# K rotary step in cross-attention made full-height on Pool, block-diagonal K built by ScalarE, with engine schedules reordered

A Trainium2 kernel in raw Bass, reviewed for correctness before it was run.

## The reference

~~~python
import numpy as np
import jax
import jax.numpy as jnp
def _softmax(x, axis=-1):
    return jax.nn.softmax(x, axis=axis)
def _gelu(x):
    return jax.nn.gelu(x, approximate=True)
def _silu(x):
    return jax.nn.silu(x)
def _sigmoid(x):
    return jax.nn.sigmoid(x)
def _layernorm(x, axis=-1, eps=1e-05):
    m = jnp.mean(x, axis=axis, keepdims=True)
    v = jnp.var(x, axis=axis, keepdims=True)
    return (x - m) / jnp.sqrt(v + eps)
def _scatter_add(tgt, idx, src, axis=0):
    return tgt.at[idx].add(src)
def _segment_sum(src, seg, n):
    return jax.ops.segment_sum(src, seg, n)
kernel_name = 'mk_decoder_postln_d1_seqx_r8_723cc0'
def setup_inputs(seed: int=0):
    np.random.seed(seed)
    _w = jnp.asarray
    def _rec_inputs():
        import jax
        import jax.numpy as jnp
        _rk = jax.random.key(seed)
        x = -0.0003929 + 0.9999 * jax.random.normal(jax.random.fold_in(_rk, 1), (4, 256, 512), jnp.float32)
        _lenS = 256 - jax.random.randint(jax.random.fold_in(_rk, 7), (4,), 0, max(1, 256 // 4) + 1, jnp.int32)
        _lenS2 = 64 - jax.random.randint(jax.random.fold_in(_rk, 8), (4,), 0, max(1, 64 // 4) + 1, jnp.int32)
        _ctx_4096P = jax.random.normal(jax.random.fold_in(_rk, 11), (4, 16, 512), jnp.float32)
        _ctx_4096c = jax.random.dirichlet(jax.random.fold_in(_rk, 511), 0.3 * jnp.ones((16,), jnp.float32), (4, 64))
        _ctx_4096t = jnp.einsum('bsk,bkd->bsd', _ctx_4096c, _ctx_4096P)
        _ctx_4096t = _ctx_4096t * jax.lax.rsqrt(jnp.mean(jnp.square(_ctx_4096t)) + 1e-12) * 0.953939
        ctx_4096 = 2.81802e-05 + 1.00001 * (_ctx_4096t + 0.3 * jax.random.normal(jax.random.fold_in(_rk, 611), (4, 64, 512), jnp.float32))
        _validS = jnp.arange(256)[None, :] < _lenS[:, None]
        _validS2 = jnp.arange(64)[None, :] < _lenS2[:, None]
        _causal = jnp.tril(jnp.ones((256, 256), dtype=bool))
        mask_BxSxS2_ff0 = jnp.where(jnp.ones((4, 256, 64), dtype=bool), 0.0, -1000000000.0).astype(jnp.float32)
        return (x, ctx_4096, mask_BxSxS2_ff0)
    x, ctx_4096, mask_BxSxS2_ff0 = _rec_inputs()
    def _L0_attn_setup():
        import math
        import jax, jax.numpy as jnp
        import numpy as np
        IN_F, OUT_F, HID = (512, 512, 512)
        WINDOW, STRIPES = (6, 3)
        def make_sparse_mask(n_in=IN_F, n_out=OUT_F, window=WINDOW, stripes=STRIPES):
            m = np.zeros((n_in, n_out), dtype=np.float32)
            stride = int(math.sqrt(n_in))
            for k in range(stripes):
                ps = stride * k
                for i in range(0, n_in, window):
                    m[ps + i:ps + i + window, i:i + window] = 1.0
            mb = m.astype(bool)
            return jnp.asarray((mb | mb.T).astype(np.float32))
        key = jax.random.key(seed)
        k1, k2, k3, k4 = jax.random.split(key, 4)
        scale = 1.0 / math.sqrt(IN_F)
        x = jax.random.normal(k1, (8, 96, IN_F), dtype=jnp.float32)
        w1 = jax.random.normal(k2, (HID, IN_F), dtype=jnp.float32) * scale
        w2 = jax.random.normal(k3, (OUT_F, HID), dtype=jnp.float32) * scale
        b2 = jax.random.normal(k4, (OUT_F,), dtype=jnp.float32) * scale
        return {'x': x, 'w1': w1, 'w2': w2, 'b2': b2, 'sparse_mask': make_sparse_mask()}
    _L0_attn_all = _L0_attn_setup()
    _L0_attn_in = {k: v for k, v in _L0_attn_all.items() if k in ('w1', 'w2', 'b2', 'sparse_mask')}
    del _L0_attn_all
    def _L0_xattn_setup():
        import jax, jax.numpy as jnp
        import numpy as np
        B, S, D = (4, 128, 512)
        HQ, HKV, DK, DV = (32, 8, 128, 128)
        def apply_rope(x, positions):
            d = x.shape[-1]
            inv_freq = 1.0 / 10000.0 ** (jnp.arange(0, d, 2, dtype=jnp.float32) / d)
            ang = positions.astype(jnp.float32)[:, None] * inv_freq[None, :]
            cos = jnp.cos(ang)[None, None]
            sin = jnp.sin(ang)[None, None]
            x1, x2 = (x[..., :d // 2], x[..., d // 2:])
            return jnp.concatenate([x1 * cos - x2 * sin, x2 * cos + x1 * sin], axis=-1)
        key = jax.random.key(seed)
        ks = jax.random.split(key, 8)
        return {'query': jax.random.normal(ks[0], (B, S, D), jnp.float32), 'key': jax.random.normal(ks[1], (B, S, D), jnp.float32), 'value': jax.random.normal(ks[2], (B, S, D), jnp.float32), 'mask': jnp.zeros((B, S, S), jnp.float32), 'wq': jax.random.normal(ks[3], (D, HQ * DK), jnp.float32) * 0.02, 'wk': jax.random.normal(ks[4], (D, HKV * DK), jnp.float32) * 0.02, 'wv': jax.random.normal(ks[5], (D, HKV * DV), jnp.float32) * 0.02, 'wo': jax.random.normal(ks[6], (HQ * DV, D), jnp.float32) * 0.02, 'curr_seq_pos': 0}
    _L0_xattn_all = _L0_xattn_setup()
    _L0_xattn_in = {k: v for k, v in _L0_xattn_all.items() if k in ('wq', 'wk', 'wv', 'wo')}
    del _L0_xattn_all
    def _L0_ffn_setup():
        import jax, jax.numpy as jnp
        import numpy as np
        IMAGE_START_POS = 34
        Q_START = IMAGE_START_POS + 72 + 1
        Q_END = -1
        LORA_ALPHA = 32
        LORA_RANK = 16
        SCALING = LORA_ALPHA / LORA_RANK
        key = jax.random.key(seed)
        ks = jax.random.split(key, 7)
        B_, S, D, O, E, R = (4, 256, 512, 512, 8, LORA_RANK)
        s = 0.02
        return {'x': jax.random.normal(ks[0], (B_, S, D), jnp.float32), 'W': jax.random.normal(ks[1], (O, D), jnp.float32) * s, 'b': jax.random.normal(ks[2], (O,), jnp.float32) * s, 'A': jax.random.normal(ks[3], (E, R, D), jnp.float32) * s, 'B': jax.random.normal(ks[4], (E, O, R), jnp.float32) * s, 'router_W': jax.random.normal(ks[5], (E, D), jnp.float32) * s, 'router_b': jax.random.normal(ks[6], (E,), jnp.float32) * s}
    _L0_ffn_all = _L0_ffn_setup()
    _L0_ffn_in = {k: v for k, v in _L0_ffn_all.items() if k in ('W', 'b', 'A', 'B', 'router_W', 'router_b')}
    del _L0_ffn_all
    return {'x': x, 'ctx_4096': ctx_4096, 'mask_BxSxS2_ff0': mask_BxSxS2_ff0, 'L0_attn_w1': _L0_attn_in['w1'], 'L0_attn_w2': _L0_attn_in['w2'], 'L0_attn_b2': _L0_attn_in['b2'], 'L0_attn_sparse_mask': _L0_attn_in['sparse_mask'], 'L0_xattn_wq': _L0_xattn_in['wq'], 'L0_xattn_wk': _L0_xattn_in['wk'], 'L0_xattn_wv': _L0_xattn_in['wv'], 'L0_xattn_wo': _L0_xattn_in['wo'], 'L0_ffn_W': _L0_ffn_in['W'], 'L0_ffn_b': _L0_ffn_in['b'], 'L0_ffn_A': _L0_ffn_in['A'], 'L0_ffn_B': _L0_ffn_in['B'], 'L0_ffn_router_W': _L0_ffn_in['router_W'], 'L0_ffn_router_b': _L0_ffn_in['router_b']}
def reference(x, ctx_4096, mask_BxSxS2_ff0, L0_attn_w1, L0_attn_w2, L0_attn_b2, L0_attn_sparse_mask, L0_xattn_wq, L0_xattn_wk, L0_xattn_wv, L0_xattn_wo, L0_ffn_W, L0_ffn_b, L0_ffn_A, L0_ffn_B, L0_ffn_router_W, L0_ffn_router_b):
    import jax
    import jax.numpy as jnp
    def _L0_attn_ref(x, w1, w2, b2, sparse_mask):
        import math
        import jax, jax.numpy as jnp
        import numpy as np
        IN_F, OUT_F, HID = (512, 512, 512)
        WINDOW, STRIPES = (6, 3)
        def make_sparse_mask(n_in=IN_F, n_out=OUT_F, window=WINDOW, stripes=STRIPES):
            m = np.zeros((n_in, n_out), dtype=np.float32)
            stride = int(math.sqrt(n_in))
            for k in range(stripes):
                ps = stride * k
                for i in range(0, n_in, window):
                    m[ps + i:ps + i + window, i:i + window] = 1.0
            mb = m.astype(bool)
            return jnp.asarray((mb | mb.T).astype(np.float32))
        attn = jnp.einsum('ds,td->st', w1, w2) * sparse_mask
        y = jnp.einsum('bds,st->bdt', x, attn) + b2
        return jax.nn.gelu(y, approximate=False)
    def _L0_xattn_ref(query, key, value, mask, wq, wk, wv, wo, curr_seq_pos):
        import jax, jax.numpy as jnp
        import numpy as np
        B, S, D = (4, 128, 512)
        HQ, HKV, DK, DV = (32, 8, 128, 128)
        def apply_rope(x, positions):
            d = x.shape[-1]
            inv_freq = 1.0 / 10000.0 ** (jnp.arange(0, d, 2, dtype=jnp.float32) / d)
            ang = positions.astype(jnp.float32)[:, None] * inv_freq[None, :]
            cos = jnp.cos(ang)[None, None]
            sin = jnp.sin(ang)[None, None]
            x1, x2 = (x[..., :d // 2], x[..., d // 2:])
            return jnp.concatenate([x1 * cos - x2 * sin, x2 * cos + x1 * sin], axis=-1)
        bs, sq, _ = query.shape
        sk = key.shape[1]
        n_groups = HQ // HKV
        q = (query @ wq).reshape(bs, sq, HQ, DK).transpose(0, 2, 1, 3)
        k = (key @ wk).reshape(bs, sk, HKV, DK)
        v = (value @ wv).reshape(bs, sk, HKV, DV)
        k = jnp.repeat(k, n_groups, axis=2).transpose(0, 2, 1, 3)
        v = jnp.repeat(v, n_groups, axis=2).transpose(0, 2, 1, 3)
        scale = jnp.sqrt(jnp.float32(DK))
        pos = curr_seq_pos + jnp.arange(sq)
        q = apply_rope(q, pos)
        k = apply_rope(k, curr_seq_pos + jnp.arange(sk))
        scores = jnp.einsum('bhqd,bhkd->bhqk', q, k) / scale
        m = jax.lax.dynamic_slice(mask, (0, curr_seq_pos, 0), (bs, sq, sk))
        attn = jax.nn.softmax(scores + m[:, None, :, :], axis=-1)
        out = jnp.einsum('bhqk,bhkd->bhqd', attn, v)
        out = out.transpose(0, 2, 1, 3).reshape(bs, sq, HQ * DV)
        return out @ wo
    def _L0_ffn_ref(x, W, b, A, B, router_W, router_b):
        import jax, jax.numpy as jnp
        import numpy as np
        IMAGE_START_POS = 34
        Q_START = IMAGE_START_POS + 72 + 1
        Q_END = -1
        LORA_ALPHA = 32
        LORA_RANK = 16
        SCALING = LORA_ALPHA / LORA_RANK
        x_q = x[:, Q_START:Q_END, :]
        q = x_q.mean(axis=1)
        logits = q @ router_W.T + router_b
        routing = jax.nn.softmax(logits, axis=-1)
        base = x @ W.T + b
        t = jnp.einsum('bsd,erd->bser', x, A)
        lora = jnp.einsum('bser,eor,be->bso', t, B, routing) * SCALING
        return base + lora
    x = _layernorm(x + _L0_attn_ref(x, L0_attn_w1, L0_attn_w2, L0_attn_b2, L0_attn_sparse_mask), axis=-1)
    x = _layernorm(x + _L0_xattn_ref(x, ctx_4096, ctx_4096, mask_BxSxS2_ff0, L0_xattn_wq, L0_xattn_wk, L0_xattn_wv, L0_xattn_wo, 0), axis=-1)
    x = _layernorm(x + _L0_ffn_ref(x, L0_ffn_W, L0_ffn_b, L0_ffn_A, L0_ffn_B, L0_ffn_router_W, L0_ffn_router_b), axis=-1)
    return x
_drawn_inputs = setup_inputs
def setup_inputs(seed=0):
    import zlib
    import numpy as np
    out = dict(_drawn_inputs(seed))
    spreads = {}
    factors = {'L0_attn_b2': 2.768,
     'L0_xattn_wq': 3.007,
     'L0_xattn_wk': 3.011,
     'L0_ffn_b': 3.228,
     'L0_ffn_router_W': 21.442,
     'L0_ffn_router_b': 200.0}
    for name, (base, spread) in spreads.items():
        noise = np.random.default_rng([zlib.crc32(name.encode()), seed]).standard_normal(out[name].shape)
        drawn = base * np.exp(spread * noise) if base else spread * noise
        out[name] = jnp.asarray(drawn.astype(out[name].dtype))
    for name, factor in factors.items():
        out[name] = (out[name] * factor).astype(out[name].dtype)
    return out
~~~

## The kernel before

This version failed with a data race:

~~~text
RaceCondition: Serialization hazard (Pool instruction with Q7 core 4 reading SBUF partitions 64-79 then Pool instruction with Q7 core 0 reading SBUF partitions 64-79): the earlier instruction is Pool instruction #62 and engine Pool is only synchronized with Pool instructions through #59 when the current instruction issues; two Q7 cores both reading, or both writing, the same 16 SBUF partitions at the same time can corrupt data and hang the Pool engine (seen on trn2 hardware). Make the Pool engine wait for the earlier instruction's completion before it issues the current one.
Earlier instruction:
I-3247 :  PL TensorTensor wait:S[wkv_hi]>=2 out=[dt.float32r@KVl_set+512:[[1024, 128], [1, 512]]] in=[dt.float32@KVr_set+512:[[1024, 128], [1, 512]], dt.float32@KVh_set+512:[[1024, 128], [1, 512]]] op=AluOpType.subtract  update:S[wkv_lo]++1
Current instruction:
I-3252 :  PL TensorTensor out=[dt.float32@KBD_set+65728:[[1024, 64], [256, 4], [1, 64]]] in=[dt.float32@KC_set+16384:[[256, 64], [1, 256]], dt.float32@KSW_set+16384:[[256, 64], [1, 256]]] op=AluOpType.add  update:S[k_add]++1
~~~

Parts that the change does not touch are left out, as marked.

~~~python
from contextlib import ExitStack
import math
import numpy as np
import concourse.bass as bass
from concourse import mybir
F32 = mybir.dt.float32
F32R = mybir.dt.float32r
I32 = mybir.dt.int32
ACT = mybir.ActivationFunctionType
ALU = mybir.AluOpType
AX_X = mybir.AxisListType.X
P = 128
LN_EPS = 1e-5
RSQRT_GUESS = float(0x5F3759DF)
NEWTON_STEPS = 3
ROUTE_FROM, ROUTE_END = 107, -1
LORA_SCALING = 2.0
def rope_tables(dk, positions):
    inv_freq = (1.0 / np.float32(10000.0) ** (np.arange(0, dk, 2, dtype=np.float32) / np.float32(dk))).astype(np.float32)
    ang = inv_freq[:, None] * np.arange(positions, dtype=np.float32)[None, :]
    cos, sin = np.cos(ang), np.sin(ang)
    return np.stack([np.concatenate([cos, cos]), np.concatenate([sin, sin])]).astype(np.float32)
def decoder_layer(nc, x, ctx_in, amask, w1, w2, b2, smask, wq, wk, wv, wo, fW, fb, fA, fB, rW, rb, rope, out):
    B, S, D = x.shape
    KS = ctx_in.shape[1]
    HQ, DK = wq.shape[1] // P, P
    HKV = wk.shape[1] // P
    G = HQ // HKV
    E, R = fA.shape[0], fA.shape[1]
    C = D // P
    NT = B * S // P
    TPB = S // P
    HALF = 512
    assert (B, S, D, KS, G, E * R) == (4, 256, 512, 64, 4, 128)
# ... lines 35 to 40 left out
    with ExitStack() as es:
        def sb(name, shape, dt=F32):
            return es.enter_context(nc.sbuf_tensor(name, shape, dt))
        def sem(name):
            return es.enter_context(nc.semaphore(name))
        X = sb("X", [P, NT, D])
# ... lines 47 to 54 left out
        CTh, CTl = (sb(f"CT{s}", [P, C, B * KS], F32R) for s in "hl")
        CTX = sb("CTX", [P, 2, D])
        KBD = sb("KBD", [P, B, 2, P])
        KC, KSW = (sb(n, [P, B * KS]) for n in ("KC", "KSW"))
        VTh, VTl = (sb(f"VT{s}", [P, B * KS], F32R) for s in "hl")
        QR = sb("QR", [P, 2, 2, HALF])
        QS = sb("QS", [P, 2, 2, HALF])
        SM = sb("SM", [P, 2, HALF])
        PTh, PTl = (sb(f"PT{s}", [P, 2, B * S], F32R) for s in "hl")
        MSK = sb("MSK", [P, NT, KS])
        COS = sb("COS", [P, S])
        SIN = sb("SIN", [P, S])
        ID = sb("ID", [P, P])
        MX = sb("MX", [P, 2, NT])
        SU = sb("SU", [P, 2, NT])
        RI = sb("RI", [P, 2, NT])
        BST = sb("BST", [P, 2, 6])
        MV = sb("MV", [P, NT, 2])
        VE = sb("VE", [P, NT])
        RS = sb("RS", [P, NT])
        NW = sb("NW", [P, NT])
        NM = sb("NM", [P, NT])
        VH = sb("VH", [P, NT])
        TS = sb("TS", [P, NT, C])
        QT = sb("QT", [P, C, B])
        RWT = sb("RWT", [P, C, E])
        RB = sb("RB", [B, E])
        LG = sb("LG", [B, 4, E])
        LS = sb("LS", [B, 4])
        R2 = sb("R2", [B, E * R])
        RT = sb("RT", [P, B])
        bank = es.enter_context(nc.psum_tensor("bank", [P, 8, 512], F32))
        QB_BANK, S_BANK, T_BANK, PV_BANK = 2, 4, 5, 6
# ... lines 88 to 100 left out
        SMASK = QR[:, :, :, :].rearrange("p a f n -> p (a f) n")
        block = es.enter_context(nc.Block())
        f32 = lambda ap: ap.bitcast(F32)
        UNITS = 2 * G // 2
        def q_bank(u, f):
            return QB_BANK if f else u % 2
        def n_rot(g, u, f):
            return 2 * UNITS * g + 2 * u + f + 1
        def n_unit(g, u):
            return UNITS * g + u + 1
        def n_vw(g, n):
# ... lines 112 to 138 left out
        F_BANKS = (1, 3, 3, 2, 2, 1, 1)
        LORA_BANKS, ROUTE_BANK = (4, 3), 5
        X_AT = (1, 3, 4, 5, 6, 7, 9, 11)
        X1_AT = (8, 10, 12, 13, 14, 15, 16, 17)
        LAST = HKV - 1
        @block.sync
        def _(sp):
            def load(dst, src, name):
                sp.dma_start(dst, src).then_inc(sm[name], 16)
            for c in range(C):
# ... lines 149 to 151 left out
            for i in range(2):
                sp.dma_start(X[:, i, :], x_v[:, i, :]).then_inc(x_in[i], 16)
            load(SMASK, rows(smask), "mask_in")
            sp.dma_start(X[:, 2:4, :], x_v[:, 2:4, :]).then_inc(x_in[2], 16)
            load(CTX[:, :, :], ctx_v, "ctx_in_")
            load(QS[0:1, 0, 0, :], b2.rearrange("(a n) -> a n", a=1), "b2_in")
            for i in (2, 3):
                sp.dma_start(X[:, 2 * i:2 * i + 2, :], x_v[:, 2 * i:2 * i + 2, :]).then_inc(x_in[i + 1], 16)
            load(KVr[:, 0, :, :], rows(wk)[:, :, 0:DK], "wk_in")
            load(KVr[:, 1, :, :], rows(wv)[:, :, 0:DK], "wv_in")
            load(COS[:, :], rope[0, :, :], "rope_in")
            load(SIN[:, :], rope[1, :, :], "rope_in")
            load(MSK[:, :, :], amask_v, "amask_in")
            load(RB[:, :], rb.rearrange("(a n) -> a n", a=1).broadcast_to([B, E]), "rb_in")
            sp.wait_ge(sm["w2t_mm"], C)
            load(WQr[:, :, :], rows(wq)[:, :, 0:G * DK], "wq_in")
            sp.wait_ge(sm["w1_lo_even"], 2)
            sp.wait_ge(sm["w1_lo_odd"], 2)
            load(WOr[:, :, :], rows(wo[0:G * DK, :]), "wo_in")
            with sp.Fori(1, HKV) as g:
                kv_at, q_at = sp.snap(g * DK), sp.snap(g * G * DK)
                sp.wait_ge(sm["wkv_lo"], 2 * g)
                load(KVr[:, 0, :, :], rows(wk)[:, :, bass.ds(kv_at, DK)], "wk_in")
                load(KVr[:, 1, :, :], rows(wv)[:, :, bass.ds(kv_at, DK)], "wv_in")
                sp.wait_ge(sm["wq_lo"], g * G)
# ... lines 177 to 196 left out
        def _(pe):
# ... lines 198 to 212 left out
            def x_tile(t, n):
                pe.wait_ge(x_in[t if t < 2 else 1 + t // 2], 16)
                transpose_tile(bank[:, tr_bank(n), :], [(c * P, X[:, t, c * P:(c + 1) * P]) for c in range(C)])
            def ctx_tile(i, n):
# ... lines 217 to 270 left out
            def scores(g, u):
                pe.wait_ge(sm["q_rot"], 2 * UNITS * g + 2 * u + 2)
                if u == 0:
                    pe.wait_ge(sm["k_rot"], g + 1)
                for t in range(4):
                    b = 2 * (u // 2) + t // TPB
                    for f in range(2):
                        m = pe.matmul(by_head(bank[:, S_BANK, :], t), QR[:, u % 2, f, t * P:(t + 1) * P],
                                      KBD[:, b, f, :].rearrange("p (a k) -> p a k", a=2), start=f == 0, stop=f == 1)
                m.then_inc(sm["s_mm"], 1)
            def probs_transpose(g, u):
                pe.wait_ge(sm["p_done"], UNITS * g + u + 1)
# ... lines 283 to 624 left out
            attend(LAST, 7)
            pe.wait_ge(sm["pt_lo"], n_unit(LAST, 3))
            x2_tile(1)
            pe.wait_ge(sm["q_rot"], n_rot(LAST, 2, 0))
            base(0)
            pe.wait_ge(sm["s_sub"], n_unit(LAST, 3))
            x2_tile(2)
            pe.wait_ge(sm["x_added"], n_added(LAST, 6))
# ... lines 633 to 674 left out
        def _(act):
            def copy(o, i):
                return act.activation(o, i, ACT.Copy)
            def tr_hi(n, o, dst):
                act.wait_ge(sm["tr_mm"], n + 1)
                copy(dst, o.rearrange("p (c n) -> p c n", n=dst.shape[-1])).then_inc(sm["tr_hi"], 1)
            def w2_hi(t):
                act.wait_ge(sm["w2t_mm"], t + 1)
                copy(WQh[:, :, t * P:(t + 1) * P], bank[:, t, :].rearrange("p (c n) -> p c n", n=P)).then_inc(sm["w2t_hi"], 1)
            def w1_hi(c):
                act.wait_ge(w1_in[c], 16)
                copy(WOh[:, c, :], WOr[:, c, :]).then_inc(sm["w1_hi"], 1)
            def b2_hi():
                act.wait_ge(sm["b2_in"], 16)
                copy(PTh[0:1, 0, 0:D], QS[0:1, 0, 0, :]).then_inc(sm["b2_hi"], 1)
            def at_hi(s):
                act.wait_ge(sm["at_masked"], s + 1)
                copy(VWh[:, 0, s, :], bank[:, (4, 5, 0, 1)[s], :]).then_inc(sm["at_hi"], 1)
            def x_hi(t, n):
                tr_hi(n, bank[:, tr_bank(n), :], XTh[:, :, t * P:(t + 1) * P])
# ... lines 695 to 702 left out
            def wq_hi(g, h):
# ... lines 704 to 707 left out
                else:
                    act.wait_ge(sm["q_mm"], n_rot(g - 1, 2 + pair, 1))
                copy(wq_split(WQh, h), wq_head(WQr, h)).then_inc(sm["wq_hi"], 1)
            def wo_hi(g, h):
                act.wait_ge(sm["wo_in"], 16 * (g + 1))
                if isinstance(g, int) and g == 0:
                    act.wait_ge(sm["at_mm"], C)
                else:
                    act.wait_ge(sm["vw_mm"], 2 * G * g - 3 + h)
                copy(WOh[:, h, :], WOr[:, h, :]).then_inc(sm["wo_hi"], 1)
            def wkv_hi(g):
                act.wait_ge(sm["wk_in"], 16 * (g + 1))
                act.wait_ge(sm["wv_in"], 16 * (g + 1))
                if counted(g):
                    act.wait_ge(sm["k_mm"], g)
                    act.wait_ge(sm["v_mm"], g)
                copy(KVh[:, :, :, :], KVr[:, :, :, :]).then_inc(sm["wkv_hi"], 1)
            def k_swap(g):
                act.wait_ge(sm["k_mm"], g + 1)
                if counted(g):
                    act.wait_ge(sm["k_add"], g)
                for lo, hi in ((0, 64), (64, 0)):
                    m = copy(KSW[lo:lo + 64, :], k_out(g)[hi:hi + 64])
                m.then_inc(sm["k_sw"], 1)
            def v_hi(g):
                act.wait_ge(sm["v_mm"], g + 1)
                if counted(g):
                    act.wait_ge(sm["vw_mm"], 2 * G * g)
                copy(VTh[:, :], v_out(g)).then_inc(sm["v_hi"], 1)
            def k_spread(g):
                act.wait_ge(sm["k_add"], g + 1)
                copy(KBD[64:128, :, 0, KS:2 * KS], KBD[0:64, :, 0, 0:KS])
                copy(KBD[0:64, :, 1, 0:KS], KBD[64:128, :, 1, KS:2 * KS]).then_inc(sm["k_rot"], 1)
            def q_copy(g, u, f):
                n = 2 * UNITS * g + 2 * u
                act.wait_ge(sm["q_mm"], n + f + 1)
                if f == 0 and counted(n - 2):
                    act.wait_ge(sm["q_rot"], n - 2)
                copy(QS[:, u % 2, f, :], bank[:, q_bank(u, f), :]).then_inc(sm["q_cp"], 1)
            def exps(g, u):
                act.wait_ge(sm["s_sub"], UNITS * g + u + 1)
                act.activation(SM[:, u % 2, :], SM[:, u % 2, :], ACT.Exp).then_inc(sm["s_exp"], 1)
            def pt_hi(g, u):
                act.wait_ge(sm["t_mm"], UNITS * g + u + 1)
                if u % 2 == 0 and counted(g):
                    act.wait_ge(sm["pv_mm"], NT * g - 4 + 2 * u)
                copy(PTh[:, u % 2, u // 2 * HALF:(u // 2 + 1) * HALF], bank[:, T_BANK, :]).then_inc(sm["pt_hi"], 1)
            def vw_hi(g, n, b):
                bp, h = n // G, n % G
                pair, par = h // 2, h % 2
# ... lines 758 to 760 left out
                for j in range(2):
                    m = copy(VWh[64 * par:64 * par + 64, pair, 2 * bp + j, :], bank[64 * j:64 * j + 64, b, :])
                m.then_inc(sm["vw_hi"], 1)
            def f_hi(j):
                act.wait_ge(sm["f_mm"], j + 1)
                if j < 4:
                    act.wait_ge(sm["q_mm"], n_rot(LAST, 2 + j // 2, 1))
                    copy(f_part(WQh, j), split2(bank[:, F_BANKS[j], :])).then_inc(sm["f_hi"], 1)
                else:
                    act.wait_ge(sm["vw_mm"], n_vw(LAST, j))
                    copy(WOh[:, j - 4, :], bank[:, F_BANKS[j], :]).then_inc(sm["f_hi"], 1)
            def normalize(k, t):
                act.wait_ge(sm["ln_shift"], 2 * (t // 2 + 1))
# ... lines 774 to 778 left out
            def routed(half):
# ... lines 780 to 785 left out
                act.wait_ge(sm["ts_out"], half + 1)
                copy(PTh[:, 0, half * HALF:(half + 1) * HALF], QS[:, 0, half, :]).then_inc(sm["ts_hi"], 1)
            def out_scale(m):
                if m < 3:
# ... lines 790 to 866 left out
            q_copy(0, 3, 1)
            pt_hi(0, 1)
            wq_hi(1, 2)
            wq_hi(1, 3)
            vw_hi(0, 5, 3)
            wo_hi(1, 1)
            exps(0, 2)
            with act.Fori(1, LAST) as g:
                q_copy(g, 0, 0)
                vw_hi(g - 1, 6, 6)
                wo_hi(g, 2)
                q_copy(g, 0, 1)
                pt_hi(g - 1, 2)
                vw_hi(g - 1, 7, 3)
                wo_hi(g, 3)
                k_spread(g)
                exps(g - 1, 3)
                v_hi(g)
                wkv_hi(g + 1)
                vw_hi(g, 0, 3)
                q_copy(g, 1, 0)
                pt_hi(g - 1, 3)
                exps(g, 0)
                q_copy(g, 1, 1)
                vw_hi(g, 1, 3)
                q_copy(g, 2, 0)
                pt_hi(g, 0)
                vw_hi(g, 2, 3)
                q_copy(g, 2, 1)
# ... lines 896 to 899 left out
                q_copy(g, 3, 0)
                k_swap(g + 1)
                pt_hi(g, 1)
                vw_hi(g, 4, 3)
                wo_hi(g + 1, 0)
                q_copy(g, 3, 1)
                wq_hi(g + 1, 2)
                exps(g, 2)
                wq_hi(g + 1, 3)
                vw_hi(g, 5, 3)
                wo_hi(g + 1, 1)
            q_copy(LAST, 0, 0)
            vw_hi(LAST - 1, 6, 6)
            wo_hi(LAST, 2)
            exps(LAST - 1, 3)
            k_spread(LAST)
            v_hi(LAST)
            vw_hi(LAST - 1, 7, 3)
            pt_hi(LAST - 1, 2)
            wo_hi(LAST, 3)
            q_copy(LAST, 0, 1)
            q_copy(LAST, 1, 0)
            pt_hi(LAST - 1, 3)
            exps(LAST, 0)
            q_copy(LAST, 1, 1)
            q_copy(LAST, 2, 0)
            vw_hi(LAST, 0, 3)
            vw_hi(LAST, 1, 6)
# ... lines 928 to 973 left out
        def _(dve):
# ... lines 975 to 990 left out
            def ones_row():
                dve.wait_ge(sm["ones_set"], 1)
                dve.tensor_copy(PTh[0:1, 1, 0:P], KSW[0:1, 0:P]).then_inc(sm["b2_lo"], 1)
            def x_lo(t, n):
                w = slice(t * P, (t + 1) * P)
# ... lines 996 to 999 left out
            def masked(s):
# ... lines 1001 to 1003 left out
                a = bank[:, (4, 5, 0, 1)[s], :]
                dve.tensor_tensor(a, a, SMASK[:, s, :], ALU.mult).then_inc(sm["at_masked"], 1)
            def at_lo(s):
                dve.wait_ge(sm["at_hi"], s + 1)
                lo_part(VWl[:, 0, s, :], bank[:, (4, 5, 0, 1)[s], :], VWh[:, 0, s, :]).then_inc(sm["at_lo"], 1)
            def stats(k, t):
                n = NT * k + t
                if k == 2:
                    dve.wait_ge(sm["fy_out"], t + 1)
                else:
                    dve.wait_ge(sm["x_added"], n_added(LAST, t) if k else t + 1)
                dve.bn_stats(BST[:, t % 2, :], X[:, t, :]).then_inc(sm["ln_stats"], 1)
                dve.wait_ge(sm["ln_stats"], n + 1)
                dve.bn_aggr(MV[:, t, :], BST[:, t % 2, :]).then_inc(sm["ln_mean"], 1)
            def guess(k, m):
                i = 3 * (4 * k + m)
                v, r = VE[:, 2 * m:2 * m + 2], RS[:, 2 * m:2 * m + 2]
# ... lines 1021 to 1030 left out
            def newton(k, m):
# ... lines 1032 to 1035 left out
                for _ in range(NEWTON_STEPS):
                    for j in range(2):
                        dve.wait_ge(sm["ln_newton"], i - 1 + j)
                        dve.tensor_scalar(w[j], r[j], r[j], vh[j], ALU.mult, ALU.mult).then_inc(sm["ln_newton"], 1)
                    for j in range(2):
                        dve.wait_ge(sm["ln_newton"], i + 1 + j)
                        dve.tensor_scalar(r[j], w[j], 1.5, r[j], ALU.add, ALU.mult).then_inc(sm["ln_newton"], 1)
                    i += 4
            def normalize(k, t):
                dve.wait_ge(sm["ln_newton"], 4 * NEWTON_STEPS * (4 * k + t // 2 + 1))
                dve.tensor_scalar(X[:, t, :], X[:, t, :], MV[:, t, 0:1], RS[:, t:t + 1],
                                  ALU.subtract, ALU.mult).then_inc(sm["ln_out"], 1)
            def residual(t):
                dve.wait_ge(sm["gelu_done"], t + 1)
                dve.tensor_tensor(X[:, t, :], X[:, t, :], bank[:, y_bank(t), :], ALU.add).then_inc(sm["x_added"], 1)
            def by_pos(table, copies, n):
                return table[:, 0:n].unsqueeze(1).broadcast_to([P, copies, n])
            def k_cos(g):
                dve.wait_ge(sm["k_sw"], g + 1)
                if isinstance(g, int) and g == 0:
                    dve.wait_ge(sm["rope_in"], 32)
                if counted(g):
                    dve.wait_ge(sm["k_add"], g)
                dve.tensor_tensor(KC[:, :].rearrange("p (b k) -> p b k", b=B), k_out(g).rearrange("p (b k) -> p b k", b=B),
                                  by_pos(COS, B, KS), ALU.mult).then_inc(sm["k_cos"], 1)
            def v_lo(g):
                dve.wait_ge(sm["v_hi"], g + 1)
                lo_part(VTl[:, :], v_out(g), VTh[:, :]).then_inc(sm["v_lo"], 1)
            def q_cos(g, u, f):
                dve.wait_ge(sm["q_cp"], n_rot(g, u, f))
                if isinstance(g, int) and g == 0 and u == 0:
                    dve.wait_ge(sm["rope_in"], 32)
                q = bank[:, q_bank(u, f), :].rearrange("p (b s) -> p b s", b=2)
                dve.tensor_tensor(q, q, by_pos(COS, 2, S), ALU.mult).then_inc(sm["q_cos"], 1)
            def q_rot(g, u, f):
                n = 2 * UNITS * g + 2 * u
                if f == 0:
                    dve.wait_ge(sm["q_cos"], n + 2)
                    dve.wait_ge(sm["q_sin"], n + 2)
                    if counted(UNITS * g + u - 1):
                        dve.wait_ge(sm["s_mm"], UNITS * g + u - 1)
                dve.tensor_tensor(QR[:, u % 2, f, :], bank[:, q_bank(u, f), :], QS[:, u % 2, 1 - f, :],
                                  ALU.add if f else ALU.subtract).then_inc(sm["q_rot"], 1)
            def sm_rows(u):
                return SM[:, u % 2, :].rearrange("p (r k) -> p r k", k=KS)
            def s_rows():
                return bank[:, S_BANK, :].rearrange("p (r k) -> p r k", k=KS)
            def mask_scores(g, u):
                dve.wait_ge(sm["s_mm"], n_unit(g, u))
                if isinstance(g, int) and g == 0 and u == 0:
                    dve.wait_ge(sm["amask_in"], 16)
                s = bank[:, S_BANK, :].rearrange("p (a n) -> p a n", a=2)
                m = MSK[:, u // 2 * 4:(u // 2 + 1) * 4, :].rearrange("p t k -> p (t k)").unsqueeze(1).broadcast_to([P, 2, 4 * KS])
                dve.scalar_tensor_tensor(out=s, in0=s, scalar=1.0 / math.sqrt(DK), in1=m, op0=ALU.mult, op1=ALU.add)\
                    .then_inc(sm["s_masked"], 1)
            def row_max(g, u):
                dve.wait_ge(sm["s_masked"], UNITS * g + u + 1)
                dve.tensor_reduce(MX[:, u % 2, :], s_rows(), AX_X, ALU.max).then_inc(sm["s_max"], 1)
            def shift(g, u):
                dve.wait_ge(sm["s_max"], UNITS * g + u + 1)
                if counted(UNITS * g + u - 1):
                    dve.wait_ge(sm["t_mm"], UNITS * g + u - 1)
                m = MX[:, u % 2, :].rearrange("p (a t) -> p a t", a=2).unsqueeze(3).broadcast_to([P, 2, 4, KS])
                dve.tensor_tensor(SM[:, u % 2, :].rearrange("p (t a k) -> p a t k", a=2, k=KS),
                                  bank[:, S_BANK, :].rearrange("p (a t k) -> p a t k", a=2, k=KS), m, ALU.subtract).then_inc(sm["s_sub"], 1)
            def row_sum(g, u):
                dve.wait_ge(sm["s_exp"], UNITS * g + u + 1)
                dve.tensor_reduce(SU[:, u % 2, :], sm_rows(u), AX_X, ALU.add).then_inc(sm["s_sum"], 1)
            def row_inverse(g, u):
                dve.wait_ge(sm["s_sum"], UNITS * g + u + 1)
                dve.reciprocal(RI[:, u % 2, :], SU[:, u % 2, :]).then_inc(sm["s_inv"], 1)
            def pt_lo(g, u):
                dve.wait_ge(sm["pt_hi"], UNITS * g + u + 1)
                at = (slice(0, P), u % 2, slice(u // 2 * HALF, (u // 2 + 1) * HALF))
                lo_part(PTl[at], bank[:, T_BANK, :], PTh[at]).then_inc(sm["pt_lo"], 1)
            def vw_lo(g, n, b):
                bp, h = n // G, n % G
                pair, par = h // 2, h % 2
                dve.wait_ge(sm["vw_hi"], 2 * G * g + n + 1)
                for j in range(2):
                    o = (slice(64 * par, 64 * par + 64), pair, 2 * bp + j, slice(0, D))
                    m = lo_part(VWl[o], bank[64 * j:64 * j + 64, b, :], VWh[o])
                m.then_inc(sm["vw_lo"], 1)
            def accumulate(g, t):
                dve.wait_ge(sm["pv_mm"], NT * g + t + 1)
                dve.tensor_tensor(X[:, t, :], X[:, t, :], bank[:, PV_BANK + t % 2, :], ALU.add)\
# ... lines 1122 to 1133 left out
            def x2_lo(t):
# ... lines 1135 to 1137 left out
                dve.tensor_reduce(TS[:, t, :], o.rearrange("p (c n) -> p c n", n=P)[:, :, a:b],
                                  AX_X, ALU.add).then_inc(sm["tile_sum"], 1)
                tr_lo(18 + t, o, XTh[:, :, w], XTl[:, :, w])
            def mean_tokens():
                dve.wait_ge(sm["tile_sum"], NT)
                ts = TS[:, :, :].rearrange("p (b i) c -> p i c b", i=TPB)
                dve.tensor_tensor(QT[:, :, :], ts[:, 0, :, :], ts[:, 1, :, :], ALU.add).then_inc(sm["mean_out"], 1)
            def router_shift():
                dve.wait_ge(sm["lg_mm"], 1)
                dve.wait_ge(sm["rb_in"], 16)
                dve.scalar_tensor_tensor(out=LG[:, 0, :], in0=bank[0:B, ROUTE_BANK, 0:E], scalar=1.0 / (S + ROUTE_END - ROUTE_FROM),
                                         in1=RB[:, :], op0=ALU.mult, op1=ALU.add).then_inc(sm["lg_step"], 1)
                dve.wait_ge(sm["lg_step"], 1)
                dve.tensor_reduce(LS[:, 0:1], LG[:, 0, :], AX_X, ALU.max).then_inc(sm["lg_step"], 1)
                dve.wait_ge(sm["lg_step"], 2)
                dve.tensor_scalar(LG[:, 1, :], LG[:, 0, :], LS[:, 0:1], None, ALU.subtract).then_inc(sm["lg_step"], 1)
            def router_probs():
                dve.wait_ge(sm["lg_exp"], 1)
                dve.tensor_reduce(LS[:, 1:2], LG[:, 2, :], AX_X, ALU.add).then_inc(sm["lg_step"], 1)
                dve.wait_ge(sm["lg_step"], 4)
                dve.reciprocal(LS[:, 2:3], LS[:, 1:2]).then_inc(sm["lg_step"], 1)
                dve.wait_ge(sm["lg_step"], 5)
                dve.tensor_scalar(R2[:, :].rearrange("p (e r) -> p e r", e=E),
                                  LG[:, 2, :].unsqueeze(2).broadcast_to([B, E, R]), LS[:, 2:3], LORA_SCALING,
                                  ALU.mult, ALU.mult).then_inc(sm["r_out"], 1)
            def route_out():
                dve.wait_ge(sm["rt_mm"], 1)
# ... lines 1165 to 1169 left out
            def out_add(t):
                dve.wait_ge(sm["fy_mm"], t + 1)
                dve.wait_ge(sm["bias_in"], t + 1)
                dve.tensor_tensor(X[:, t, :], X[:, t, :], bank[:, fy_bank(t), :], ALU.add).then_inc(sm["fy_out"], 1)
            def out_last():
                newton(2, 3)
                dve.wait_ge(sm["ln_newton"], 4 * NEWTON_STEPS * (4 * 2 + 4))
                dve.tensor_scalar(NM[:, 6:8], MV[:, 6:8, 0], -1.0, None, ALU.mult).then_inc(sm["last_shift"], 1)
                dve.wait_ge(sm["last_shift"], 1)
                dve.tensor_tensor(NM[:, 6:8], NM[:, 6:8], RS[:, 6:8], ALU.mult).then_inc(sm["last_shift"], 1)
                dve.tensor_scalar(X[:, 6, :], X[:, 6, :], MV[:, 6, 0:1], RS[:, 6:7],
                                  ALU.subtract, ALU.mult).then_inc(sm["out_even"], 1)
            ones_row()
            w2_lo(0)
# ... lines 1184 to 1266 left out
            q_rot(0, 2, 0)
            row_max(0, 1)
            q_rot(0, 2, 1)
            shift(0, 1)
            q_cos(0, 3, 0)
            row_sum(0, 1)
            pt_lo(0, 0)
            row_inverse(0, 1)
            k_cos(1)
            vw_lo(0, 4, 3)
            q_cos(0, 3, 1)
            pt_lo(0, 1)
            q_rot(0, 3, 0)
            mask_scores(0, 2)
            q_rot(0, 3, 1)
            row_max(0, 2)
            accumulate(0, 0)
            shift(0, 2)
            vw_lo(0, 5, 3)
            row_sum(0, 2)
            row_inverse(0, 2)
            with dve.Fori(1, LAST) as g:
                q_cos(g, 0, 0)
                vw_lo(g - 1, 6, 6)
                q_cos(g, 0, 1)
                mask_scores(g - 1, 3)
                row_max(g - 1, 3)
                q_rot(g, 0, 0)
# ... lines 1295 to 1338 left out
                shift(g, 2)
                q_cos(g, 3, 1)
                accumulate(g, 0)
                q_rot(g, 3, 0)
                row_sum(g, 2)
                q_rot(g, 3, 1)
                row_inverse(g, 2)
                vw_lo(g, 5, 3)
            q_cos(LAST, 0, 0)
            mask_scores(LAST - 1, 3)
            row_max(LAST - 1, 3)
            shift(LAST - 1, 3)
            vw_lo(LAST - 1, 6, 6)
            row_sum(LAST - 1, 3)
            accumulate(LAST - 1, 1)
            v_lo(LAST)
            row_inverse(LAST - 1, 3)
            vw_lo(LAST - 1, 7, 3)
            pt_lo(LAST - 1, 2)
            q_cos(LAST, 0, 1)
            q_rot(LAST, 0, 0)
            q_rot(LAST, 0, 1)
            q_cos(LAST, 1, 0)
            pt_lo(LAST - 1, 3)
            accumulate(LAST - 1, 2)
            mask_scores(LAST, 0)
            row_max(LAST, 0)
# ... lines 1366 to 1448 left out
            router_probs()
            route_out()
            routed_lo(0)
            routed_lo(1)
            out_add(0)
            out_add(1)
            stats(2, 0)
            stats(2, 1)
            guess(2, 0)
            out_add(2)
            stats(2, 2)
            out_add(3)
            out_add(4)
            stats(2, 3)
            stats(2, 4)
            guess(2, 1)
            out_add(5)
            stats(2, 5)
            out_add(6)
            guess(2, 2)
            stats(2, 6)
            out_add(7)
            stats(2, 7)
            guess(2, 3)
            out_last()
        @block.gpsimd
        def _(pool):
            def wq_lo(g, h):
# ... lines 1477 to 1487 left out
            def newton(k, m):
# ... lines 1489 to 1491 left out
                for _ in range(NEWTON_STEPS):
                    pool.tensor_tensor(w, r, r, ALU.mult).then_inc(sm["ln_newton"], 1)
                    pool.wait_ge(sm["ln_newton"], i + 1)
                    pool.tensor_tensor(w, w, vh, ALU.mult).then_inc(sm["ln_newton"], 1)
                    pool.wait_ge(sm["ln_newton"], i + 2)
                    pool.tensor_scalar(w, w, 1.5, None, ALU.add).then_inc(sm["ln_newton"], 1)
                    pool.wait_ge(sm["ln_newton"], i + 3)
                    pool.tensor_tensor(r, r, w, ALU.mult).then_inc(sm["ln_newton"], 1)
                    pool.wait_ge(sm["ln_newton"], i + 4)
                    i += 4
            def q_sin(g, u, f):
                pool.wait_ge(sm["q_cp"], n_rot(g, u, f))
                if isinstance(g, int) and g == 0 and u == 0:
                    pool.wait_ge(sm["rope_in"], 32)
                q = QS[:, u % 2, f, :].rearrange("p (b s) -> p b s", b=2)
                pool.tensor_tensor(q, q, SIN[:, :].unsqueeze(1).broadcast_to([P, 2, S]), ALU.mult)\
                    .then_inc(sm["q_sin"], 1)
            def probs(g, u):
                pool.wait_ge(sm["s_inv"], UNITS * g + u + 1)
                s = SM[:, u % 2, :].rearrange("p (r k) -> p r k", k=KS)
                pool.tensor_tensor(s, s, RI[:, u % 2, :].unsqueeze(2).broadcast_to([P, 2 * 4, KS]), ALU.mult)\
                    .then_inc(sm["p_done"], 1)
            def k_sin(g):
                pool.wait_ge(sm["k_sw"], g + 1)
                if isinstance(g, int) and g == 0:
                    pool.wait_ge(sm["rope_in"], 32)
                k = KSW[:, :].rearrange("p (b k) -> p b k", b=B)
                pool.tensor_tensor(k, k, SIN[:, 0:KS].unsqueeze(1).broadcast_to([P, B, KS]), ALU.mult)\
                    .then_inc(sm["k_sin"], 1)
            def k_add(g):
                pool.wait_ge(sm["k_sin"], g + 1)
                pool.wait_ge(sm["k_cos"], g + 1)
                if isinstance(g, int) and g == 0:
                    pool.wait_ge(sm["kbd_zero"], 1)
                else:
                    pool.wait_ge(sm["s_mm"], UNITS * g)
                kc, ks = (a[:, :].rearrange("p (b k) -> p b k", b=B) for a in (KC, KSW))
                pool.tensor_tensor(KBD[0:64, :, 0, 0:KS], kc[0:64], ks[0:64], ALU.subtract)
                pool.tensor_tensor(KBD[64:128, :, 1, KS:2 * KS], kc[64:128], ks[64:128], ALU.add)\
                    .then_inc(sm["k_add"], 1)
            def w1_lo(c):
                pool.wait_ge(sm["w1_hi"], c + 1)
                pool.tensor_tensor(WOl[:, c, :], WOr[:, c, :], f32(WOh[:, c, :]), ALU.subtract)\
                    .then_inc(sm["w1_lo_odd"], 1)
            def mean_shift(k, m):
                pair = slice(2 * m, 2 * m + 2)
                pool.wait_ge(sm["ln_newton"], 4 * NEWTON_STEPS * (4 * k + m + 1))
                pool.tensor_tensor(NM[:, pair], MV[:, pair, 0], RS[:, pair], ALU.mult).then_inc(sm["ln_shift"], 1)
                pool.wait_ge(sm["ln_shift"], 8 * (k - 1) + 2 * m + 1)
                pool.tensor_scalar(NM[:, pair], NM[:, pair], -1.0, None, ALU.mult).then_inc(sm["ln_shift"], 1)
            def add_bias(t):
                pool.wait_ge(sm["fb_in"], 16)
                pool.wait_ge(sm["tr_mm"], 18 + t + 1)
                pool.tensor_tensor(X[:, t, :], X[:, t, :], WOr[:, 3, :], ALU.add).then_inc(sm["bias_in"], 1)
            pool.memset(ID[:, :], 0.0).then_inc(sm["ident"], 1)
            pool.wait_ge(sm["ident"], 1)
            pool.affine_select(out=ID[:, :], in_=ID[:, :], compare_op=ALU.not_equal, fill=1.0, base=0,
                               pattern=[[-1, P]], channel_multiplier=1).then_inc(sm["ident"], 1)
            pool.memset(KSW[0:1, 0:P], 1.0).then_inc(sm["ones_set"], 1)
            pool.memset(KBD[:, :, :, :], 0.0).then_inc(sm["kbd_zero"], 1)
            w1_lo(1)
            w1_lo(3)
# ... lines 1554 to 1571 left out
            k_add(0)
            q_sin(0, 1, 0)
            q_sin(0, 1, 1)
            q_sin(0, 2, 0)
            q_sin(0, 2, 1)
            probs(0, 0)
            wq_lo(1, 0)
            wq_lo(1, 1)
            q_sin(0, 3, 0)
            k_sin(1)
            probs(0, 1)
            wo_lo(1, 0)
            q_sin(0, 3, 1)
            wq_lo(1, 2)
            wq_lo(1, 3)
            wo_lo(1, 1)
            probs(0, 2)
            with pool.Fori(1, LAST) as g:
                q_sin(g, 0, 0)
                wo_lo(g, 2)
                q_sin(g, 0, 1)
                k_add(g)
                wo_lo(g, 3)
                wkv_lo(g + 1, 0)
                wkv_lo(g + 1, 1)
                probs(g - 1, 3)
                q_sin(g, 1, 0)
                q_sin(g, 1, 1)
                probs(g, 0)
                q_sin(g, 2, 0)
                q_sin(g, 2, 1)
                wq_lo(g + 1, 0)
                probs(g, 1)
                wq_lo(g + 1, 1)
                q_sin(g, 3, 0)
                k_sin(g + 1)
                wo_lo(g + 1, 0)
                q_sin(g, 3, 1)
                wq_lo(g + 1, 2)
                wq_lo(g + 1, 3)
                wo_lo(g + 1, 1)
                probs(g, 2)
            q_sin(LAST, 0, 0)
            k_add(LAST)
            wo_lo(LAST, 2)
            probs(LAST - 1, 3)
            wo_lo(LAST, 3)
            q_sin(LAST, 0, 1)
            q_sin(LAST, 1, 0)
            q_sin(LAST, 1, 1)
            probs(LAST, 0)
            q_sin(LAST, 2, 0)
            q_sin(LAST, 2, 1)
            q_sin(LAST, 3, 0)
            probs(LAST, 1)
            q_sin(LAST, 3, 1)
# ... lines 1628 to 1651 left out
_INS = ['x', 'ctx_4096', 'mask_BxSxS2_ff0', 'L0_attn_w1', 'L0_attn_w2', 'L0_attn_b2', 'L0_attn_sparse_mask', 'L0_xattn_wq', 'L0_xattn_wk',
        'L0_xattn_wv', 'L0_xattn_wo', 'L0_ffn_W', 'L0_ffn_b', 'L0_ffn_A', 'L0_ffn_B', 'L0_ffn_router_W', 'L0_ffn_router_b']
def kernel(**inputs):
# ... lines 1655 to 1662 left out
    for name, a in given:
        a = _np.ascontiguousarray(a)
        arrays[f"in_{name}_dram"] = a
        args.append(nc.dram_tensor(f"in_{name}_dram", a.shape, _mybir.dt.from_np(a.dtype), kind="ExternalInput").ap())
    args.append(nc.dram_tensor("out_0_dram", (b, s, d), F32, kind="ExternalOutput").ap())
# ... lines 1668 to 1671 left out
~~~

## The change

The rotated K is now formed by one 128-partition Pool add, `KC = KC + KSW`. The sign of the sine is folded into a third rope table, `SINK`, so Pool no longer issues instructions that start at partition 64. ScalarE then copies the four 64-partition blocks of the block-diagonal `KBD` directly from `KC`. Because the add no longer touches `KBD`, it moves one group earlier on Pool, `k_spread` moves forward on ScalarE, and several neighbouring steps are re-sequenced to shorten the critical path.

~~~diff
--- before.py
+++ after.py
@@ -18,9 +18,9 @@
 def rope_tables(dk, positions):
     inv_freq = (1.0 / np.float32(10000.0) ** (np.arange(0, dk, 2, dtype=np.float32) / np.float32(dk))).astype(np.float32)
     ang = inv_freq[:, None] * np.arange(positions, dtype=np.float32)[None, :]
     cos, sin = np.cos(ang), np.sin(ang)
-    return np.stack([np.concatenate([cos, cos]), np.concatenate([sin, sin])]).astype(np.float32)
+    return np.stack([np.concatenate([cos, cos]), np.concatenate([sin, sin]), np.concatenate([-sin, sin])]).astype(np.float32)
 def decoder_layer(nc, x, ctx_in, amask, w1, w2, b2, smask, wq, wk, wv, wo, fW, fb, fA, fB, rW, rb, rope, out):
     B, S, D = x.shape
     KS = ctx_in.shape[1]
     HQ, DK = wq.shape[1] // P, P
@@ -63,8 +63,9 @@
         PTh, PTl = (sb(f"PT{s}", [P, 2, B * S], F32R) for s in "hl")
         MSK = sb("MSK", [P, NT, KS])
         COS = sb("COS", [P, S])
         SIN = sb("SIN", [P, S])
+        SINK = sb("SINK", [P, KS])
         ID = sb("ID", [P, P])
         MX = sb("MX", [P, 2, NT])
         SU = sb("SU", [P, 2, NT])
         RI = sb("RI", [P, 2, NT])
@@ -160,8 +161,9 @@
             load(KVr[:, 0, :, :], rows(wk)[:, :, 0:DK], "wk_in")
             load(KVr[:, 1, :, :], rows(wv)[:, :, 0:DK], "wv_in")
             load(COS[:, :], rope[0, :, :], "rope_in")
             load(SIN[:, :], rope[1, :, :], "rope_in")
+            load(SINK[:, :], rope[2, :, 0:KS], "rope_in")
             load(MSK[:, :, :], amask_v, "amask_in")
             load(RB[:, :], rb.rearrange("(a n) -> a n", a=1).broadcast_to([B, E]), "rb_in")
             sp.wait_ge(sm["w2t_mm"], C)
             load(WQr[:, :, :], rows(wq)[:, :, 0:G * DK], "wq_in")
@@ -735,10 +737,17 @@
                     act.wait_ge(sm["vw_mm"], 2 * G * g)
                 copy(VTh[:, :], v_out(g)).then_inc(sm["v_hi"], 1)
             def k_spread(g):
                 act.wait_ge(sm["k_add"], g + 1)
-                copy(KBD[64:128, :, 0, KS:2 * KS], KBD[0:64, :, 0, 0:KS])
-                copy(KBD[0:64, :, 1, 0:KS], KBD[64:128, :, 1, KS:2 * KS]).then_inc(sm["k_rot"], 1)
+                if isinstance(g, int) and g == 0:
+                    act.wait_ge(sm["kbd_zero"], 1)
+                else:
+                    act.wait_ge(sm["s_mm"], n_unit(g - 1, 3))
+                for f in range(2):
+                    for a in range(2):
+                        m = copy(KBD[64 * a:64 * a + 64, :, f, KS * a:KS * a + KS],
+                                 KC[64 * f:64 * f + 64, :].rearrange("p (b k) -> p b k", b=B))
+                m.then_inc(sm["k_rot"], 1)
             def q_copy(g, u, f):
                 n = 2 * UNITS * g + 2 * u
                 act.wait_ge(sm["q_mm"], n + f + 1)
                 if f == 0 and counted(n - 2):
@@ -875,13 +884,13 @@
                 q_copy(g, 0, 0)
                 vw_hi(g - 1, 6, 6)
                 wo_hi(g, 2)
                 q_copy(g, 0, 1)
+                k_spread(g)
+                vw_hi(g - 1, 7, 3)
                 pt_hi(g - 1, 2)
-                vw_hi(g - 1, 7, 3)
+                exps(g - 1, 3)
                 wo_hi(g, 3)
-                k_spread(g)
-                exps(g - 1, 3)
                 v_hi(g)
                 wkv_hi(g + 1)
                 vw_hi(g, 0, 3)
                 q_copy(g, 1, 0)
@@ -908,12 +917,12 @@
                 wq_hi(g + 1, 3)
                 vw_hi(g, 5, 3)
                 wo_hi(g + 1, 1)
             q_copy(LAST, 0, 0)
+            k_spread(LAST)
             vw_hi(LAST - 1, 6, 6)
+            exps(LAST - 1, 3)
             wo_hi(LAST, 2)
-            exps(LAST - 1, 3)
-            k_spread(LAST)
             v_hi(LAST)
             vw_hi(LAST - 1, 7, 3)
             pt_hi(LAST - 1, 2)
             wo_hi(LAST, 3)
@@ -1052,20 +1061,20 @@
                 return table[:, 0:n].unsqueeze(1).broadcast_to([P, copies, n])
             def k_cos(g):
                 dve.wait_ge(sm["k_sw"], g + 1)
                 if isinstance(g, int) and g == 0:
-                    dve.wait_ge(sm["rope_in"], 32)
+                    dve.wait_ge(sm["rope_in"], 48)
                 if counted(g):
-                    dve.wait_ge(sm["k_add"], g)
+                    dve.wait_ge(sm["k_rot"], g)
                 dve.tensor_tensor(KC[:, :].rearrange("p (b k) -> p b k", b=B), k_out(g).rearrange("p (b k) -> p b k", b=B),
                                   by_pos(COS, B, KS), ALU.mult).then_inc(sm["k_cos"], 1)
             def v_lo(g):
                 dve.wait_ge(sm["v_hi"], g + 1)
                 lo_part(VTl[:, :], v_out(g), VTh[:, :]).then_inc(sm["v_lo"], 1)
             def q_cos(g, u, f):
                 dve.wait_ge(sm["q_cp"], n_rot(g, u, f))
                 if isinstance(g, int) and g == 0 and u == 0:
-                    dve.wait_ge(sm["rope_in"], 32)
+                    dve.wait_ge(sm["rope_in"], 48)
                 q = bank[:, q_bank(u, f), :].rearrange("p (b s) -> p b s", b=2)
                 dve.tensor_tensor(q, q, by_pos(COS, 2, S), ALU.mult).then_inc(sm["q_cos"], 1)
             def q_rot(g, u, f):
                 n = 2 * UNITS * g + 2 * u
@@ -1275,12 +1284,12 @@
             k_cos(1)
             vw_lo(0, 4, 3)
             q_cos(0, 3, 1)
             pt_lo(0, 1)
+            mask_scores(0, 2)
             q_rot(0, 3, 0)
-            mask_scores(0, 2)
+            row_max(0, 2)
             q_rot(0, 3, 1)
-            row_max(0, 2)
             accumulate(0, 0)
             shift(0, 2)
             vw_lo(0, 5, 3)
             row_sum(0, 2)
@@ -1347,11 +1356,11 @@
             q_cos(LAST, 0, 0)
             mask_scores(LAST - 1, 3)
             row_max(LAST - 1, 3)
             shift(LAST - 1, 3)
+            accumulate(LAST - 1, 1)
             vw_lo(LAST - 1, 6, 6)
             row_sum(LAST - 1, 3)
-            accumulate(LAST - 1, 1)
             v_lo(LAST)
             row_inverse(LAST - 1, 3)
             vw_lo(LAST - 1, 7, 3)
             pt_lo(LAST - 1, 2)
@@ -1457,12 +1466,12 @@
             guess(2, 0)
             out_add(2)
             stats(2, 2)
             out_add(3)
+            stats(2, 3)
             out_add(4)
-            stats(2, 3)
+            guess(2, 1)
             stats(2, 4)
-            guess(2, 1)
             out_add(5)
             stats(2, 5)
             out_add(6)
             guess(2, 2)
@@ -1501,9 +1510,9 @@
                     i += 4
             def q_sin(g, u, f):
                 pool.wait_ge(sm["q_cp"], n_rot(g, u, f))
                 if isinstance(g, int) and g == 0 and u == 0:
-                    pool.wait_ge(sm["rope_in"], 32)
+                    pool.wait_ge(sm["rope_in"], 48)
                 q = QS[:, u % 2, f, :].rearrange("p (b s) -> p b s", b=2)
                 pool.tensor_tensor(q, q, SIN[:, :].unsqueeze(1).broadcast_to([P, 2, S]), ALU.mult)\
                     .then_inc(sm["q_sin"], 1)
             def probs(g, u):
@@ -1513,23 +1522,16 @@
                     .then_inc(sm["p_done"], 1)
             def k_sin(g):
                 pool.wait_ge(sm["k_sw"], g + 1)
                 if isinstance(g, int) and g == 0:
-                    pool.wait_ge(sm["rope_in"], 32)
+                    pool.wait_ge(sm["rope_in"], 48)
                 k = KSW[:, :].rearrange("p (b k) -> p b k", b=B)
-                pool.tensor_tensor(k, k, SIN[:, 0:KS].unsqueeze(1).broadcast_to([P, B, KS]), ALU.mult)\
+                pool.tensor_tensor(k, k, SINK[:, :].unsqueeze(1).broadcast_to([P, B, KS]), ALU.mult)\
                     .then_inc(sm["k_sin"], 1)
             def k_add(g):
                 pool.wait_ge(sm["k_sin"], g + 1)
                 pool.wait_ge(sm["k_cos"], g + 1)
-                if isinstance(g, int) and g == 0:
-                    pool.wait_ge(sm["kbd_zero"], 1)
-                else:
-                    pool.wait_ge(sm["s_mm"], UNITS * g)
-                kc, ks = (a[:, :].rearrange("p (b k) -> p b k", b=B) for a in (KC, KSW))
-                pool.tensor_tensor(KBD[0:64, :, 0, 0:KS], kc[0:64], ks[0:64], ALU.subtract)
-                pool.tensor_tensor(KBD[64:128, :, 1, KS:2 * KS], kc[64:128], ks[64:128], ALU.add)\
-                    .then_inc(sm["k_add"], 1)
+                pool.tensor_tensor(KC[:, :], KC[:, :], KSW[:, :], ALU.add).then_inc(sm["k_add"], 1)
             def w1_lo(c):
                 pool.wait_ge(sm["w1_hi"], c + 1)
                 pool.tensor_tensor(WOl[:, c, :], WOr[:, c, :], f32(WOh[:, c, :]), ALU.subtract)\
                     .then_inc(sm["w1_lo_odd"], 1)
@@ -1580,8 +1582,9 @@
             q_sin(0, 3, 0)
             k_sin(1)
             probs(0, 1)
             wo_lo(1, 0)
+            k_add(1)
             q_sin(0, 3, 1)
             wq_lo(1, 2)
             wq_lo(1, 3)
             wo_lo(1, 1)
@@ -1589,9 +1592,8 @@
             with pool.Fori(1, LAST) as g:
                 q_sin(g, 0, 0)
                 wo_lo(g, 2)
                 q_sin(g, 0, 1)
-                k_add(g)
                 wo_lo(g, 3)
                 wkv_lo(g + 1, 0)
                 wkv_lo(g + 1, 1)
                 probs(g - 1, 3)
@@ -1604,16 +1606,16 @@
                 probs(g, 1)
                 wq_lo(g + 1, 1)
                 q_sin(g, 3, 0)
                 k_sin(g + 1)
+                k_add(g + 1)
                 wo_lo(g + 1, 0)
                 q_sin(g, 3, 1)
                 wq_lo(g + 1, 2)
                 wq_lo(g + 1, 3)
                 wo_lo(g + 1, 1)
                 probs(g, 2)
             q_sin(LAST, 0, 0)
-            k_add(LAST)
             wo_lo(LAST, 2)
             probs(LAST - 1, 3)
             wo_lo(LAST, 3)
             q_sin(LAST, 0, 1)
~~~

## The check

The check is the build for the chip, then a run in the instruction-level simulator with its race detector on. The run must end, and the outputs must be finite and agree with the reference within bounds. The ways it can end:

A. it passes
B. a data race: two accesses to the same memory (SBUF, PSUM or DRAM) that nothing orders, a PSUM bank conflict among them
C. a semaphore race: a wait that different increments can meet, or an increment or clear that is not ordered with a wait and can change what the wait sees
D. deadlock or hang: instructions wait on each other for ever, whether the build finds the cycle, the simulator stops, or the run times out
E. NaN or inf turns up in an output or on the way
F. wrong values: finite, but they differ from the reference by more than the check allows
G. a read of memory that was never written or still holds another tile's data, or an access out of bounds
H. the build refuses the kernel: no space, an operand or instruction that the hardware rules do not allow, or a check of the builder such as low-precision accumulation
I. the chip stops the program with an error

## The review, before the run

**The reported hazard.** The old second add started at partition 64, so Pool core 0 served partitions that core 4 normally serves. `pool.tensor_tensor(KC[:, :], KC[:, :], KSW[:, :], ALU.add)` covers all 128 partitions from 0. The other visible Pool operands also start at partition 0.

**Values.** `KSW` holds the swapped halves. Times `[-sin, sin]` it gives -x2·sin in the low half and x1·sin in the high half. Added to k·cos, this is the reference rotation. `k_spread` puts `KC[64f:64f+64]` into `KBD[64a:64a+64, :, f, KS*a:KS*a+KS]`, the same four blocks as before. Both sides are [64, 4, 64]. The off-diagonal blocks keep the memset zeros.

**KC.**
- `k_cos(g)` writes it, after `dve.wait_ge(sm["k_rot"], g)`, so the previous spread has finished reading.
- `k_add(g)` rewrites it after `k_sin` and `k_cos` reach g+1.
- `k_spread(g)` reads it after `k_add` reaches g+1.

**KSW.** `k_swap(g)` still waits for `k_add` to reach g, and the single add is the last reader.

**KBD.** ScalarE is now its only writer after the memset. Group 0 waits for `kbd_zero`. Later groups wait for `s_mm` at `n_unit(g - 1, 3)` = 4(g-1)+4 = 4g, which means all four score units of the previous group are done. PE waits for `k_rot` at g+1, raised once by the last of the four in-order copies.

**Counts.** `k_add` runs for 0 and 1 before the loop and for 2..7 in trips 1..6, so removing `k_add(LAST)` leaves eight. `k_spread` also totals eight. `rope_in` gets three loads of 16, and all four rope users now wait for 48, the full total.

**Space.** Visible buffers plus the probable sizes of the omitted ones come to about 202 KiB per partition. The Trainium skill's SBUF page gives roughly 208 KiB usable, so the 256 bytes of `SINK` fit.

**Deadlock, Pool.** `k_add(g+1)` now precedes `q_sin(g,3,1)` and needs `k_cos(g+1)`. On VectorE that stands before `shift(g,2)`, while the first user of that sine, `q_rot(g,3,0)`, comes later. No cycle.

**Deadlock, ScalarE loop.**
- `k_spread(g)` waits for `scores(g-1,3)` ahead of `vw_hi(g-1,7,3)` and `pt_hi(g-1,2)`. VectorE already had `mask_scores(g-1,3)` ahead of the matching low parts, so PE could not have needed them first.
- With `vw_hi(g-1,7)` ahead of `pt_hi(g-1,2)`, only the transpose of unit 3 and the attends of tiles 4..7 need unit 2's low part. Those already had to follow `vw(g-1,7)`.
- `wo_hi(g,3)` after `exps(g-1,3)` delays only `wo_lo(g,3)`. Pool then stops at `wkv_lo(g+1)`, which already lay behind that exponential.

**Deadlock, tail and prologue.**
- `k_spread(LAST)` before `vw_hi(LAST-1,6,6)` is allowed, since VectorE masks those scores before `vw_lo(LAST-1,6,6)`.
- `mask_scores(0,2)` before `q_rot(0,3,0)` is harmless: the only bank that rotation frees is bank 1, next used in group 1.
- `guess(2,1)` now follows `stats(2,3)` with no covering wait between them, so it needs its own count on `ln_mean`. `guess(2,0)` already follows `stats(2,1)` immediately, so the routine must carry that wait.

**Least trust.** `accumulate(LAST - 1, 1)` now stands before `vw_lo(LAST - 1, 6, 6)`. It hangs if PE places `attend(LAST-1,1)` behind something that waits for that low part. By bank use, the first such item is `attend(LAST-1,2)`, which reuses bank 6 and comes later in the `pv_mm` count. A conservative wait inside the omitted `vw` routine would be the exception. An omitted tail reuse of `KC` gated only on `k_add` is the other unseen risk.

A 0.80, B 0.07, C 0.02, D 0.06, E 0.005, F 0.02, G 0.005, H 0.015, I 0.005

Forecast: A.

## The result

The version passed the check.

## Why

**The reported hazard.** The message names a Pool add whose operands are 64 partitions tall and begin half-way up: `dt.float32@KC_set+16384:[[256, 64], [1, 256]]`, and 16384 / 256 is partition 64. There core 0 read partitions 64-79, which core 4 read in the earlier full-height subtract, #62, while Pool was synchronized only through #59. The new line, `pool.tensor_tensor(KC[:, :], KC[:, :], KSW[:, :], ALU.add)`, spans 128 partitions from 0, as that subtract does. Each core meets the same partitions in both.

If instruction numbers follow code order, the reported pair is before the loop. Inside the loop `wkv_lo(g + 1, 1)` stood after `k_add(g)`, and many instructions separate it from `k_add(LAST)`. The change does not move `k_add(0)`, so the new shape would be what removed the report there.

**Sign.** `k_swap` puts x2 in the low half of `KSW` and x1 in the high half. `np.concatenate([-sin, sin])` then lets one add serve both halves. Keeping `SIN` in `k_sin` would flip the sine term of the low half and give wrong values (not run).

**KC.** ScalarE now reads `KC` after `k_add` has counted, so that count no longer frees the buffer. The change moves the writer's wait accordingly: `dve.wait_ge(sm["k_rot"], g)`. For `k_cos(1)` that is 1, the end of `k_spread(0)`. Left at `k_add`, the next cosine product would still be held back in the loop by its wait on `k_sw`, which ScalarE raises in `k_swap(g + 1)` after `k_spread(g)`; the new wait states the release directly (not run).

**KBD.** The waits moved with the writer. Group 0 waits for `kbd_zero`; later groups wait for `n_unit(g - 1, 3)` = 4(g-1)+4 = 4g, the same number as the old `UNITS * g`. PE cannot start a group's scores before `k_rot`. Without the `s_mm` wait the copies could overwrite keys still being multiplied, unless the left-out PE order prevents it (not run).

**rope_in.** Three loads of 16 give 48, and all four users wait for 48. A wait left at 32 could be met by parts of all three loads (not run). The Trainium skill's page "DMA: Bandwidth & Descriptors" says that an intermediate value does not tell which bytes have landed.

**Counts.** `k_add` runs for 0 and 1 before the loop and for 2 to 7 in trips 1 to 6, so eight in all. Forgetting to drop `k_add(LAST)` would have run a ninth, whose wait on `k_sin` at 8 is already met (not run).

**Order on Pool.** `k_add(g + 1)` directly follows `k_sin(g + 1)`, so its one new dependence is `k_cos(g+1)`. That waits for `k_sw`, which `k_sin` already needed, and for `k_rot` at g+1. On ScalarE `k_spread(g)` precedes `k_swap(g + 1)`, so `k_rot` is met first. No `k_cos` call is shown from `shift(g, 2)` to the loop's end. It therefore precedes `q_rot(g, 3, 0)`, the first user of the sine that now comes after `k_add(g + 1)`.

**Not settled.** The PE order and parts of every schedule are left out. That the moves of `accumulate(LAST - 1, 1)`, `k_spread` and `exps` close no cycle is shown by the pass, not by a full trace. The earlier run stopped at its first report, so it says nothing of what came after.

## On a chip

No run on a chip is shown, so timing and numerics on silicon remain open. `k_rot` is raised by the last of four ScalarE copies alone, so it needs the three earlier ones to have landed by then. The Trainium skill's page "PSUM — Partial Sum Buffer" calls ScalarE's queue strict FIFO, and beyond that the point rests on the simulator pass.

## The review in hindsight

The forecast was right. The deciding step was to read the old fault as a start-partition matter: "the old second add started at partition 64". It then followed what the new reader of `KC` does to the buffer's release, quoting `dve.wait_ge(sm["k_rot"], g)`. The re-counts of `rope_in` to 48, `s_mm` to 4g and `k_add` to eight closed the other changed waits.

The deadlock part is less firm than it reads. "PE could not have needed them first" assumes that the earlier schedule had no deadlock, which its failed run does not show, and "Those already had to follow `vw(g-1,7)`" rests on a PE order that is left out; the pass supports the verdict, not each sentence. For Pool it named `k_cos(g+1)` without giving the reason that this is the only new wait in the loop: `k_add(g + 1)` sits right behind `k_sin(g + 1)`. The place it trusted least, the moved `accumulate(LAST - 1, 1)`, was a fair choice and did no harm.

## What to carry to other kernels

On Pool, check the start partition of every operand: an instruction that starts above partition 0 can put another core on partitions that a still-running Pool instruction uses. When a step's last reader moves to another engine, move the buffer's release to that reader's count, and move the waits on the destination along with its new writer. When a load is added to a shared DMA semaphore, raise each wait that stands for the whole set of loads to the new full total.
